# A change to a kernel

A Trainium2 kernel in raw Bass. Each change is traced through the code before it is run; then its result is given, and at the end why.

## The inputs

From the reference program:

~~~python
kernel_name = 'mk_xattn_ffn_d1_seqx_r4_c7e211'
~~~

The reference program's inputs, by name, type and shape:

~~~text
x: float32 [4, 512, 1024]
ctx_4096: float32 [4, 64, 1024]
L0_xattn_Wq: float32 [1536, 1024]
L0_xattn_Wk: float32 [384, 1024]
L0_xattn_Wv: float32 [384, 1024]
L0_xattn_Wo: float32 [1024, 1536]
L0_ffn_w_gate: float32 [2752, 1024]
L0_ffn_w_up: float32 [2752, 1024]
L0_ffn_w_down: float32 [1024, 2752]
~~~

## The kernel

This version passes the check below. Parts that the changes do not touch are left out, as marked.

~~~python
from contextlib import ExitStack
import concourse.bass as bass
from concourse import mybir
ALU = mybir.AluOpType
ACT = mybir.ActivationFunctionType
F32 = mybir.dt.float32
F16 = mybir.dt.float16
BF16 = mybir.dt.bfloat16
AX = mybir.AxisListType
P = 128
B = 4
T = 512
C = 64
S = T + C
D = 1024
KD = D // P
HD = 96
KV = 4
G = 4
H = KV * G
TT = T // P
ST = TT + 1
QC = 3
EPS = 1e-5
W_UP = 2.0 ** 6
O_UP = 2.0 ** 4
SCALE = float(HD) ** -0.5
NG = 3
NS = 4
EV = 16
I = 2752
QI = I // B
GU = 11
GU_LAST = 2 * QI - (GU - 1) * P
DN = 2
IC = -(-I // P)
I_LAST = I - (IC - 1) * P
QMAX = 127.0
S_MIN = 1e-8
MAGIC = 1.5 * 2.0 ** 23
TILES = B * TT
UNIT_STEPS = list(range(GU)) + [GU, GU + 2]
TURN_STEPS = [j + 1 for j in UNIT_STEPS[:GU]] + [j + 2 for j in UNIT_STEPS[GU:]]
NUNIT = GU + DN
def unit_shape(n):
    return (P if n < GU - 1 else GU_LAST, D) if n < GU else (P, I)
def unit_banks(n):
    return -(-unit_shape(n)[1] // 1024)
T_STEPS = (12, 13, 14, 15)
Q0_STEP = H + 2
STEPS = H + 3
PRO = [("T", t, h) for t in range(TT) for h in range(2)] + [("Q", 0, c) for c in range(QC)]
NPRO = len(PRO)
def opening():
    kv_uses = [("K", c, h) for c in range(QC) for h in range(2)] + [("V", s) for s in range(ST)]
    maxima = [("M", 0, g, t) for g in range(G) for t in range(ST)]
    uses = kv_uses[:2]
    for i, u in enumerate(kv_uses[2:]):
        few = (1, 1, 1, 1, 5, 4, 4, 3, 0)[i]
        uses += [u] + maxima[:few]
        maxima = maxima[few:]
        if u == ("V", 3):
            uses.append(("MT", 0))
    return uses
def max_uses(j):
    kv, g = j // G, j % G
    if g == 0 or kv + 1 >= KV:
        return []
    maxima = [("M", kv + 1, h, t) for h in range(G) for t in range(ST)]
    if g == 1:
        return list(zip(range(3, 10), maxima[:7]))
    if g == 2:
        return list(zip(range(2, 9), maxima[7:14]))
    return list(zip(range(0, 6), maxima[14:])) + [(7, ("MT", kv + 1))]
def bank_plan():
    uses = opening()
    for j in range(STEPS):
        uses += [u for _, u in max_uses(j)] + extra_uses(j)
    uses += wo_uses(KV - 1)
    return uses
def wo_uses(kv):
    return [("WO", kv, t, h) for h in range(2) for t in range(TT)]
def extra_uses(j):
    kv, g = j // G, j % G
    uses = []
    if g == 0 and kv + 1 < KV:
        uses += [("Q", kv + 1, c) for c in range(QC)]
    if g == 3 and kv in (1, 2):
        uses += wo_uses(kv - 1)
    if j in (H, H + 1):
        uses += wo_uses(KV - 2)[(j - H) * TT:(j - H + 1) * TT]
    uses += [("W", n, i) for n, at_step in enumerate(TURN_STEPS) if at_step == j for i in range(unit_banks(n))]
    if j in T_STEPS:
        uses += [("T", T_STEPS.index(j), h) for h in range(2)]
    if j == Q0_STEP:
        uses += [("Q", 0, c) for c in range(QC)]
    return uses
SPLITS = [("q", 2, 3), ("o", 0, 4), ("q", 3, 7), ("o", 1, 8), ("q", 0, 11), ("o", 2, 13),
          ("o_half", 0, H), ("o_half", 1, H + 1), ("q", 1, H + 2)]
NW0 = 4
HALF = QC * D // 2
def stage_plan():
    plan = []
    for j in range(STEPS):
        plan += [(s[:2], j) for s in SPLITS if s[2] == j]
        plan += [(("w", n), j) for n, at_step in enumerate(UNIT_STEPS) if at_step == j]
    return [p[0] for p in plan], [p[1] for p in plan]
STAGE, STAGE_STEP = stage_plan()
NW = len(STAGE)
assert NW % 2 == 0 and NW0 % 2 == 0
class Kept:
    def __init__(self, nc, ctx):
        def sb(name, shape, dt):
            return ctx.enter_context(nc.sbuf_tensor(name, shape, dt))
        self.ident = sb("ident", [P, P], F32)
        self.ident_b = sb("ident_b", [P, P], BF16)
        self.minus_half = sb("minus_half", [P, TT], F32)
        self.s_w = sb("s_w", [P, B * NUNIT], F32)
        self.w_first = sb("w_first", [P, 4 * QC * D], BF16)
        self.w_first_in = ctx.enter_context(nc.semaphore("w_first_in"))
        self.x2_out = ctx.enter_context(nc.semaphore("x2_out"))
def attention_phase(nc, x, ctxT, wqT, wkT, wvT, woT, w_gu, w_dn, x2, inv_d, gu_q, dn_q, kept):
    uses = bank_plan()
    at = {u: i for i, u in enumerate(uses)}
    NU = len(uses)
    with ExitStack() as ctx:
        def sb(name, shape, dt):
            return ctx.enter_context(nc.sbuf_tensor(name, shape, dt))
        def sem(name):
            return ctx.enter_context(nc.semaphore(name))
        def psum(name, shape, dt):
            return ctx.enter_context(nc.psum_tensor(name, shape, dt))
        ident, ident_b, minus_half = kept.ident, kept.ident_b, kept.minus_half
        s_w, w_first, w_first_in, x2_out = kept.s_w, kept.w_first, kept.w_first_in, kept.x2_out
        x_acc = sb("x_acc", [P, TT, D], F32)
        xc = sb("xc", [P, 2, D], F32)
        stats = sb("stats", [P, TT, 2, 6], F32)
        mean_var = sb("mean_var", [P, TT, 2], F32)
        var_eps = sb("var_eps", [P, TT], F32)
        rstd = sb("rstd", [P, TT], F32)
        xnT_hi = sb("xnT_hi", [P, KD, S], F16)
        xnT_lo = sb("xnT_lo", [P, KD, S], F16)
        ctx_in = sb("ctx_in", [P, KD, C], F32)
        w_in = sb("w_in", [P, 2, 3072], F32)
        wq_hi = sb("wq_hi", [P, 3072], F16)
        wq_lo = sb("wq_lo", [P, 3072], F16)
        wo_hi = sb("wo_hi", [P, 3072], F16)
        wo_lo = sb("wo_lo", [P, 3072], F16)
        wk_hi, wk_lo, wv_hi, wv_lo = [w_first[:, i * 3072:(i + 1) * 3072].bitcast(F16) for i in range(4)]
        q_hi = sb("q_hi", [P, 2, G, T], F16)
        q_lo = sb("q_lo", [P, 2, G, T], F16)
        k_hi = sb("k_hi", [P, KV, S], F16)
        k_lo = sb("k_lo", [P, KV, S], F16)
        v_sb = sb("v_sb", [P, ST, KV, HD + 1], F32)
        p_sb = sb("p_sb", [P, 2, ST, T], F32)
        o_hi = sb("o_hi", [P, 2, QC, T], F16)
# ... lines 157 to 169 left out
        m_row = sb("m_row", [P, T], F16)
        ps_g = [psum(f"ps_g{i}", [P, 512], F32) for i in range(NG)]
        ps_s = [psum(f"ps_s{i}", [P, 512], F32) for i in range(NS)]
        ps_o = psum("ps_o", [P, 512], F32)
# ... lines 174 to 208 left out
        m_in = sem("m_in")
        acc_done = sem("acc_done")
        reader = {"T": ev_lo, "K": ev_lo, "Q": ev_lo, "V": v_done, "M": mx_red, "MT": m_neg, "W": w_copied,
                  "WO": acc_done}
        split_kinds = ("T", "K", "Q")
        def kind_uses(kind):
            same = split_kinds if kind in split_kinds else (kind,)
            return [u for u in uses if u[0] in same]
        place = {u: kind_uses(u[0]).index(u) for u in uses}
        count = {kind: len(kind_uses(kind)) for kind in reader}
        NEV, NACC, NM = count["T"], count["WO"], count["M"]
        block = ctx.enter_context(nc.Block())
        def bank(b, u):
            return ps_g[(PRO.index(u) if b is None else at[u]) % NG]
        def filled(eng, b, u):
            eng.wait_ge(g_done, PRO.index(u) + 1 if b is None else b * NU + (NPRO + at[u] + 1))
        def split_no(b, u):
            return PRO.index(u) + 1 if b is None else b * NEV + (NPRO + place[u] + 1)
        def tile_no(b, t):
            return t if b is None else b * TT + (TT + t)
        def split_to(kind, k):
            if kind == "q":
                return wq_hi[:], wq_lo[:]
            cols = slice(k * HALF, (k + 1) * HALF) if kind == "o_half" else slice(0, 2 * HALF)
            return wo_hi[:, cols], wo_lo[:, cols]
        def staged(eng, b, n):
            eng.wait_ge(w_in_s[n % 2], (n // 2 + 1) * EV if b is None else b * (NW // 2 * EV) + (
                (NW0 // 2 + n // 2 + 1) * EV))
        def item_no(b, n):
            return n + 1 if b is None else b * NW + (NW0 + n + 1)
        @block.sync
        def _(sp):
            def load_stage(b, n):
                sp.wait_ge(w_out, item_no(b, n - 2))
                kind, k = STAGE[n]
                if kind == "w":
                    rows, cols = unit_shape(k)
                    src = (w_gu[bass.ds(b * (2 * QI) + k * P, rows), :] if k < GU
                           else w_dn[bass.ds(b * (DN * P) + (k - GU) * P, P), :])
                    sp.dma_start(w_in[0:rows, n % 2, 0:cols], src).then_inc(w_in_s[n % 2], EV)
                elif kind == "o_half":
                    sp.dma_start(w_in[:, n % 2, 0:HALF], woT[KV - 1, :, k * HALF:(k + 1) * HALF]).then_inc(
                        w_in_s[n % 2], EV)
                else:
                    sp.dma_start(w_in[:, n % 2, :], (wqT if kind == "q" else woT)[k]).then_inc(w_in_s[n % 2], EV)
            def store_tile(b, u):
                blocks = -(-unit_shape(u)[1] // P)
                last = ("W", u, unit_banks(u) - 1)
                sp.wait_ge(w_copied, b * count["W"] + (place[last] + 1))
                dst = gu_q[bass.ds(b * GU + u, 1)] if u < GU else dn_q[bass.ds(b * DN + (u - GU), 1)]
                sp.dma_start(dst.rearrange("o p c -> (o p) c"), w_t[:, 0:blocks * P]).then_inc(w_stored, EV)
            def load_tokens(b, t):
                if t >= 2:
                    filled(sp, b, ("T", t - 2, 1))
                elif b is not None:
                    sp.wait_ge(g_done, b * NU + NPRO)
                row = t * P if b is None else ((b + 1) % B) * T + t * P
                sp.dma_start(xc[:, t % 2, :], x[bass.ds(row, P), :]).then_inc(x_in[t % 2], EV)
            def sums_to_columns(b, j):
                sp.wait_ge(raw_done, b * H + (j + 2))
                sp.dma_start(sum_col[:], o_raw[HD:HD + 1, j % 2, :]).then_inc(sum_in, EV)
            def inverses_to_all(b, j):
                sp.wait_ge(inv_done, b * H + (j + 1))
                sp.dma_start(inv_d[j], inv_col[:]).then_inc(inv_out, EV)
                sp.wait_ge(inv_out, b * (H * EV) + (j + 1) * EV)
                sp.wait_ge(o_mul, b * H + (j + 2))
                sp.dma_start(inv_sum[0:HD, :], inv_d[j].rearrange("p i -> (p i)").partition_broadcast(HD)).then_inc(
                    inv_in, EV)
            sp.sem_inc(x2_out, EV)
            sp.sem_inc(w_stored, EV)
            load_tokens(None, 0)
            load_tokens(None, 1)
            sp.dma_start(w_in[:, 0, :], wqT[0]).then_inc(w_in_s[0], EV)
            sp.dma_start(ctx_in[:], ctxT[0]).then_inc(ctx_in_s, EV)
            load_tokens(None, 2)
            load_tokens(None, 3)
            sp.dma_start(w_in[:, 1, :], wkT).then_inc(w_in_s[1], EV)
            for n, w in ((2, wvT), (3, wqT[1])):
                sp.wait_ge(w_out, n - 1)
                sp.dma_start(w_in[:, n % 2, :], w).then_inc(w_in_s[n % 2], EV)
            with sp.Fori(0, B) as b:
                loaded = 2
                for n in range(loaded):
                    load_stage(b, n)
                for j in range(STEPS):
                    if 2 <= j < STEPS - 1:
                        inverses_to_all(b, j - 2)
                    while loaded < NW and STAGE_STEP[loaded] <= j:
                        load_stage(b, loaded)
                        loaded += 1
                    if j == T_STEPS[0] - 2:
                        load_tokens(b, 0)
                        load_tokens(b, 1)
                        sp.wait_ge(ctx_lo, b + 1)
                        sp.dma_start(ctx_in[:], ctxT[bass.ds((b + 1) % B, 1)].rearrange("o p k c -> (o p) k c")).then_inc(
                            ctx_in_s, EV)
                    for t in (2, 3):
                        if j == T_STEPS[t - 2] + 1:
                            load_tokens(b, t)
                    if 1 <= j <= H:
                        sums_to_columns(b, j - 1)
                    if loaded < NW and STAGE_STEP[loaded] <= j + 2 and loaded - 2 < sum(at <= j for at in STAGE_STEP) - 1:
                        load_stage(b, loaded)
                        loaded += 1
                    if j == 1:
                        sp.wait_ge(x2_out, b * (EV * 2) + EV)
                        sp.dma_start(x_acc[:], x[bass.ds(b * T, T), :].rearrange("(t p) d -> p t d", p=P)).then_inc(
                            acc_in, EV)
                    for u, at_step in enumerate(TURN_STEPS):
                        if at_step == j:
                            store_tile(b, u)
                for h in range(2):
                    sp.wait_ge(acc_done, b * NACC + (place[("WO", KV - 1, TT - 1, h)] + 2))
                    c = slice(h * 512, (h + 1) * 512)
                    sp.dma_start(x2[bass.ds(b * T, T), c].rearrange("(t p) d -> p t d", p=P), x_acc[:, :, c]).then_inc(
                        x2_out, EV)
            sp.wait_ge(w_stored, EV * NUNIT * B + EV)
            for i in range(2):
                sp.wait_ge(x_in[i], EV * (TT // 2) * (B + 1))
            sp.wait_ge(ctx_in_s, EV * (B + 1))
        @block.gpsimd
        def _(pool):
            nc.gpsimd.memset(minus_half[:], -0.5).then_inc(consts, 1)
            nc.gpsimd.memset(ident[:], 1.0).then_inc(consts, 1)
            pool.wait_ge(consts, 2)
            nc.gpsimd.affine_select(out=ident[:], in_=ident[:], pattern=[[-1, P]], compare_op=ALU.is_equal,
                                    fill=0.0, base=0, channel_multiplier=1).then_inc(consts, 1)
            pool.wait_ge(consts, 3)
            nc.gpsimd.tensor_copy(ident_b[:], ident[:]).then_inc(consts, 1)
            def power(b, t):
                pool.wait_ge(ln_st, tile_no(b, t) * 4 + 4)
                nc.gpsimd.tensor_tensor(rstd[:, t:t + 1], var_eps[:, t:t + 1], minus_half[:, t:t + 1],
                                        ALU.pow).then_inc(ln_pow, 1)
            for t in range(TT):
                power(None, t)
            with pool.Fori(0, B) as b:
                for t in range(TT):
                    power(b, t)
            pool.wait_ge(g_done, (B - 1) * NU + NPRO + at[("V", ST - 1)] + 1)
            pool.wait_ge(w_stored, EV * NUNIT + EV)
            nc.gpsimd.dma_start(w_first[:, 0:GU * D].rearrange("p (u c) -> p u c", u=GU),
                                gu_q[0:GU].rearrange("u p c -> p u c")).then_inc(w_first_in, EV)
        @block.tensor
        def _(pe):
            def claim(b, u):
                if b is None:
                    if PRO.index(u) >= NG:
                        pe.wait_ge(ev_lo, PRO.index(u) - NG + 1)
                elif at[u] >= NG:
                    v = uses[at[u] - NG]
                    before = {"WO": 1, "T": NPRO, "K": NPRO, "Q": NPRO}.get(v[0], 0)
                    pe.wait_ge(reader[v[0]], b * count[v[0]] + (place[v] + 1 + before))
                else:
                    pe.wait_ge(acc_done, b * NACC + 1)
                return bank(b, u)
            def three(o, pairs):
                for i, (l_hi, l_lo, r_hi, r_lo) in enumerate(pairs):
                    nc.tensor.matmul(o, l_hi, r_hi, start=(i == 0), stop=False)
                    nc.tensor.matmul(o, l_hi, r_lo, start=False, stop=False)
                    mm = nc.tensor.matmul(o, l_lo, r_hi, start=False, stop=(i == len(pairs) - 1))
                return mm
            def transposes(b, t, h):
                if h == 0:
                    pe.wait_ge(ln_y, tile_no(b, t) + 1)
                o = claim(b, ("T", t, h))
                for i in range(4):
                    c = (4 * h + i) * P
                    mm = nc.tensor.transpose(o[:, i * P:(i + 1) * P], xc[:, t % 2, c:c + P], ident[:])
                mm.then_inc(g_done, 1)
            def k_proj(b, q, h):
                o = claim(b, ("K", q, h))[:, 0:S // 2]
                s = slice(h * (S // 2), (h + 1) * (S // 2))
                ws = [slice(c * QC * P + q * P, c * QC * P + (q + 1) * P) for c in range(KD)]
                three(o, [(wk_hi[:, w], wk_lo[:, w], xnT_hi[:, c, s], xnT_lo[:, c, s])
                          for c, w in enumerate(ws)]).then_inc(g_done, 1)
            def v_proj(b, s):
                if s == 0:
                    pe.wait_ge(w_out, 3)
                rows = P if s < TT else C
                o = claim(b, ("V", s))[0:rows, 0:KV * HD]
                t = slice(s * P, s * P + rows)
                ws = [slice(c * KV * HD, (c + 1) * KV * HD) for c in range(KD)]
                three(o, [(xnT_hi[:, c, t], xnT_lo[:, c, t], wv_hi[:, w], wv_lo[:, w])
                          for c, w in enumerate(ws)]).then_inc(g_done, 1)
            def q_proj(b, kv, q):
                if b is None:
                    pe.wait_ge(w_out, 1)
                elif q == 0:
                    pe.wait_ge(w_out, item_no(b, -1 if kv == 1 else STAGE.index(("q", kv))))
                o = claim(b, ("Q", kv, q))
                ws = [slice(c * QC * P + q * P, c * QC * P + (q + 1) * P) for c in range(KD)]
                three(o[:], [(wq_hi[:, w], wq_lo[:, w], xnT_hi[:, c, 0:T], xnT_lo[:, c, 0:T])
                             for c, w in enumerate(ws)]).then_inc(g_done, 1)
            def max_scores(b, kv, g, t):
                if g == 0 and t == 0:
                    pe.wait_ge(ev_lo, split_no(b, ("Q", kv, QC - 1) if kv else ("K", 0, 1)))
                o = claim(b, ("M", kv, g, t))
                if t < TT:
                    mm = nc.tensor.matmul(o[:], q_hi[0:HD, kv % 2, g, t * P:(t + 1) * P], k_hi[0:HD, kv, 0:T],
                                          start=True, stop=True)
                else:
                    for i in range(TT):
                        mm = nc.tensor.matmul(o[:, i * C:(i + 1) * C], q_hi[0:HD, kv % 2, g, i * P:(i + 1) * P],
                                              k_hi[0:HD, kv, T:S], start=True, stop=True)
                mm.then_inc(g_done, 1)
            def max_rows(b, kv):
                o = claim(b, ("MT", kv))
                pe.wait_ge(mx_done, b * KV + (kv + 1))
                for t in range(TT):
                    mm = nc.tensor.transpose(o[0:G, t * P:(t + 1) * P], mx[:, t, :], ident[:])
                mm.then_inc(g_done, 1)
            def score_tile(b, j, t):
                kv, g = j // G, j % G
                if g == 0 and t == 0:
                    pe.wait_ge(m_in, b * (EV * KV) + (kv + 1) * EV)
                i = j * ST + t
                rows = P if t < TT else C
                pe.wait_ge(p_done, b * (H * ST) + (i + 1))
                o = ps_s[i % NS][0:rows, :]
                ks = slice(t * P, t * P + rows)
                nc.tensor.matmul(o, k_hi[0:HD + 1, kv, ks], q_hi[0:HD + 1, kv % 2, g, :], start=True, stop=False)
                nc.tensor.matmul(o, k_hi[0:HD, kv, ks], q_lo[0:HD, kv % 2, g, :], start=False, stop=False)
                nc.tensor.matmul(o, k_lo[0:HD, kv, ks], q_hi[0:HD, kv % 2, g, :], start=False,
                                 stop=True).then_inc(s_done, 1)
            def pv_tile(b, j, t):
                kv = j // G
                rows = P if t < TT else C
                if j == 0 and t == 0:
                    pe.wait_ge(v_done, b * ST + ST)
                if t == 0:
                    pe.wait_ge(raw_done, b * H + (j + 1))
                pe.wait_ge(p_done, b * (H * ST) + (NS + j * ST + t + 1))
                mm = nc.tensor.matmul(ps_o[0:HD + 1, :], v_sb[0:rows, t, kv, :], p_sb[0:rows, j % 2, t, :],
                                      start=(t == 0), stop=(t == ST - 1))
                if t == ST - 1:
                    mm.then_inc(pv_done, 1)
            def weight_transposes(b, u, g):
                rows, cols = unit_shape(u)
                o = claim(b, ("W", u, g)).bitcast(BF16)
                if g == 0:
                    pe.wait_ge(w_out, item_no(b, STAGE.index(("w", u))))
                for c in range(8 * g, min(8 * g + 8, -(-cols // P))):
                    w = min(P, cols - c * P)
                    at_c = (c - 8 * g) * P
                    mm = nc.tensor.transpose(o[0:w, at_c:at_c + rows], w_int[0:rows, c * P:c * P + w],
                                             ident_b[0:rows, 0:rows])
                mm.then_inc(g_done, 1)
            def out_proj(b, kv, t, h):
                if t == 0 and h == 0:
                    pe.wait_ge(o_lo_s, b * H + (kv + 1) * G)
                if t == 0 and (h == 0 or kv == KV - 1):
                    pe.wait_ge(w_out, item_no(b, STAGE.index(("o", kv) if kv < KV - 1 else ("o_half", h))))
                o = claim(b, ("WO", kv, t, h))
                ts = slice(t * P, (t + 1) * P)
                ws = [slice(h * HALF + c * 512, h * HALF + (c + 1) * 512) for c in range(QC)]
                three(o[:], [(o_hi[:, kv % 2, c, ts], o_lo[:, kv % 2, c, ts], wo_hi[:, w], wo_lo[:, w])
                             for c, w in enumerate(ws)]).then_inc(g_done, 1)
            step = {"T": transposes, "K": k_proj, "V": v_proj, "Q": q_proj, "M": max_scores, "MT": max_rows, "WO": out_proj, "W": weight_transposes}
            pe.sem_inc(pv_done, 2)
            pe.wait_ge(consts, 4)
            pe.wait_ge(dconsts, 2)
            for u in PRO:
                if u == ("Q", 0, 0):
                    pe.wait_ge(ev_lo, 2 * TT)
                step[u[0]](None, *u[1:])
            pe.wait_ge(ev_lo, NPRO)
            pe.wait_ge(w_out, 2)
            with pe.Fori(0, B) as b:
                pe.wait_ge(ev_lo, b * NEV + NPRO)
                pe.wait_ge(ctx_lo, b + 1)
                for u in opening():
                    step[u[0]](b, *u[1:])
                for j in range(STEPS):
# ... lines 482 to 489 left out
                    for u in extra_uses(j):
                        if u == ("Q", 0, 0):
                            pe.wait_ge(ev_lo, split_no(b, ("T", TT - 1, 1)))
                        step[u[0]](b, *u[1:])
                for u in wo_uses(KV - 1):
                    out_proj(b, *u[1:])
        q_pieces = {q: [(q, slice(0, HD), slice(0, HD)), (G - 1, slice(HD, P), slice(32 * q, 32 * q + 32))]
                    for q in range(QC)}
        def head_rows(t_sb, kv, g):
            return t_sb[0:HD, kv % 2, g, :] if g < QC else t_sb[HD:P, kv % 2, :, :]
        def tmp_rows(g):
            return o_tmp[0:HD, 0, :] if g < QC else o_tmp[HD:P, :, :]
        @block.scalar
        def _(act):
            DOWN = 1.0 / W_UP
            def w_split(hi, b, n):
                staged(act, b, n)
                nc.scalar.activation(hi, w_in[:, n % 2, 0:hi.shape[-1]], ACT.Copy, scale=W_UP).then_inc(w_up, 1)
            def query_hi(b, kv, q):
                u = ("Q", kv, q)
                filled(act, b, u)
                for head, rows, dst in q_pieces[q]:
                    ins = nc.scalar.activation(q_hi[dst, kv % 2, head, :], bank(b, u)[rows, :], ACT.Copy, scale=DOWN)
                ins.then_inc(ev_hi, 1)
            def neg_max(b, kv):
                u = ("MT", kv)
                filled(act, b, u)
                if kv:
                    act.wait_ge(m_in, b * (EV * KV) + kv * EV)
                nc.scalar.activation(m_row[0:G, :], bank(b, u)[0:G, :], ACT.Copy, scale=-1.0).then_inc(m_neg, 1)
                act.wait_ge(m_neg, b * KV + (kv + 1))
                nc.scalar.dma_start(q_hi[HD:HD + 1, kv % 2, :, :], m_row[0:G, :]).then_inc(m_in, EV)
            def copy_raw(b, j):
                act.wait_ge(pv_done, b * H + (j + 3))
                act.wait_ge(o_mul, b * H + (j + 1))
                nc.scalar.activation(o_raw[0:HD + 1, j % 2, :], ps_o[0:HD + 1, :], ACT.Copy).then_inc(raw_done, 1)
            def lift(b, u):
                rows, cols = unit_shape(u)
                act.wait_ge(w_small, b * (3 * NUNIT) + 3 * (u + 1))
                w = w_in[0:rows, STAGE.index(("w", u)) % 2, 0:cols]
                nc.scalar.activation(w, w, ACT.Copy, bias=MAGIC, scale=w_inv[0:rows, :]).then_inc(w_up, 1)
# ... lines 531 to 545 left out
            def exps(b, j, some):
                if 0 in some:
                    act.wait_ge(pv_done, b * H + (j + 1))
                for t in some:
                    rows = P if t < TT else C
                    i = j * ST + t
                    act.wait_ge(s_done, b * (H * ST) + (i + 1))
                    nc.scalar.activation(p_sb[0:rows, j % 2, t, :], ps_s[i % NS][0:rows, :], ACT.Exp,
                                         scale=SCALE).then_inc(p_done, 1)
            def out_hi(b, j):
                kv, g = j // G, j % G
                act.wait_ge(o_mul, b * H + (j + 3))
                if g == 0 and kv >= 2:
                    filled(act, b, ("WO", kv - 2, TT - 1, 1))
                nc.scalar.activation(head_rows(o_hi, kv, g), tmp_rows(g), ACT.Copy, scale=O_UP).then_inc(o_hi_s, 1)
            act.wait_ge(dconsts, 4)
            act.sem_inc(p_done, NS)
            act.sem_inc(raw_done, 1)
            def tokens_hi(b, t, h):
                u = ("T", t, h)
                filled(act, b, u)
                nc.scalar.activation(xnT_hi[:, 4 * h:4 * h + 4, t * P:(t + 1) * P],
                                     bank(b, u).rearrange("p (k n) -> p k n", k=4), ACT.Copy).then_inc(ev_hi, 1)
            def context_hi(n):
                act.wait_ge(ctx_in_s, n * EV)
                nc.scalar.activation(xnT_hi[:, :, T:S], ctx_in[:], ACT.Copy).then_inc(ctx_hi, 1)
            def keys_hi(b, q, h):
                u = ("K", q, h)
                filled(act, b, u)
                for head, rows, dst in q_pieces[q]:
                    ins = nc.scalar.activation(k_hi[dst, head, h * (S // 2):(h + 1) * (S // 2)],
                                               bank(b, u)[rows, 0:S // 2], ACT.Copy, scale=DOWN)
                ins.then_inc(ev_hi, 1)
            def values(b, s):
                rows = P if s < TT else C
                u = ("V", s)
                filled(act, b, u)
                nc.scalar.activation(v_sb[0:rows, s, :, 0:HD],
                                     bank(b, u)[0:rows, 0:KV * HD].rearrange("p (k d) -> p k d", k=KV),
                                     ACT.Copy, scale=DOWN).then_inc(v_done, 1)
            step = {"T": tokens_hi, "K": keys_hi, "V": values, "Q": query_hi, "MT": neg_max, "W": weights_out}
# ... lines 587 to 596 left out
            def split_slices(b, j):
                for kind, k, at_step in SPLITS:
                    if at_step == j:
                        if kind == "o" and k:
                            filled(act, b, ("WO", k - 1, TT - 1, 1))
                        elif kind == "o_half":
                            filled(act, b, ("WO", KV - 2, TT - 1, k))
                        w_split(split_to(kind, k)[0], b, STAGE.index((kind, k)))
            with act.Fori(0, B) as b:
# ... lines 606 to 608 left out
                for j in range(STEPS):
# ... lines 610 to 627 left out
                    for u in extra_uses(j):
                        if u[0] in step:
                            step[u[0]](b, *u[1:])
                    if j == T_STEPS[-1]:
                        context_hi(b + 2)
                    if j >= H:
                        split_slices(b, j)
        @block.vector
        def _(dve):
            DOWN = 1.0 / W_UP
            def w_split(hi, lo, b, n):
                dve.wait_ge(w_up, item_no(b, n))
                nc.vector.scalar_tensor_tensor(lo, w_in[:, n % 2, 0:hi.shape[-1]], W_UP, hi, ALU.mult,
                                               ALU.subtract).then_inc(w_out, 1)
            def low_part(b, u, lo, src, scale, hi):
                dve.wait_ge(ev_hi, split_no(b, u))
                nc.vector.scalar_tensor_tensor(lo, src, scale, hi, ALU.mult, ALU.subtract).then_inc(ev_lo, 1)
            def layernorm(b, t):
                first = tile_no(b, t) * 4
                dve.wait_ge(x_in[t % 2], (t // 2 + 1) * EV if b is None else b * (EV * TT // 2) + (
                    TT // 2 + t // 2 + 1) * EV)
                for h in range(2):
                    nc.vector.bn_stats(stats[:, t, h, :], xc[:, t % 2, h * 512:(h + 1) * 512]).then_inc(ln_st, 1)
                dve.wait_ge(ln_st, first + 2)
                dve.nop(nofuse=True)
                nc.vector.bn_aggr(mean_var[:, t, :], stats[:, t, :, :]).then_inc(ln_st, 1)
                dve.wait_ge(ln_st, first + 3)
                nc.vector.tensor_scalar(var_eps[:, t:t + 1], mean_var[:, t, 1:2], EPS, None, ALU.add).then_inc(ln_st, 1)
                dve.wait_ge(ln_pow, tile_no(b, t) + 1)
                nc.vector.tensor_scalar(xc[:, t % 2, :], xc[:, t % 2, :], mean_var[:, t, 0:1], rstd[:, t:t + 1],
                                        ALU.subtract, ALU.mult).then_inc(ln_y, 1)
            def tokens_lo(b, t, h):
                u = ("T", t, h)
                low_part(b, u, xnT_lo[:, 4 * h:4 * h + 4, t * P:(t + 1) * P],
                         bank(b, u).rearrange("p (k n) -> p k n", k=4), 1.0,
                         xnT_hi[:, 4 * h:4 * h + 4, t * P:(t + 1) * P])
            def context_lo(n):
                dve.wait_ge(ctx_hi, n)
                nc.vector.tensor_tensor(xnT_lo[:, :, T:S], ctx_in[:], xnT_hi[:, :, T:S], ALU.subtract).then_inc(
                    ctx_lo, 1)
            def keys_lo(b, q, h):
                s = slice(h * (S // 2), (h + 1) * (S // 2))
                u = ("K", q, h)
                dve.wait_ge(ev_hi, split_no(b, u))
                for head, rows, dst in q_pieces[q]:
                    ins = nc.vector.scalar_tensor_tensor(k_lo[dst, head, s], bank(b, u)[rows, 0:S // 2], DOWN,
                                                         k_hi[dst, head, s], ALU.mult, ALU.subtract)
                ins.then_inc(ev_lo, 1)
            def query_lo(b, kv, q):
                u = ("Q", kv, q)
                dve.wait_ge(ev_hi, split_no(b, u))
                for head, rows, dst in q_pieces[q]:
                    ins = nc.vector.scalar_tensor_tensor(q_lo[dst, kv % 2, head, :], bank(b, u)[rows, :], DOWN,
                                                         q_hi[dst, kv % 2, head, :], ALU.mult, ALU.subtract)
                ins.then_inc(ev_lo, 1)
            def max_part(b, kv, g, t):
                u = ("M", kv, g, t)
                filled(dve, b, u)
                if t < TT:
                    nc.vector.tensor_reduce(mx_parts[:, t, g, 0:1], bank(b, u)[:], AX.X, ALU.max).then_inc(mx_red, 1)
                else:
                    nc.vector.tensor_reduce(mx_parts[:, :, g, 1], bank(b, u)[:, 0:TT * C].rearrange(
                        "p (t c) -> p t c", t=TT), AX.X, ALU.max).then_inc(mx_red, 1)
                if t == TT and g == G - 1:
                    dve.wait_ge(mx_red, b * NM + (place[u] + 1))
                    nc.vector.tensor_reduce(mx[:], mx_parts[:], AX.X, ALU.max).then_inc(mx_done, 1)
            def invert(b, j):
                dve.wait_ge(sum_in, b * (H * EV) + (j + 1) * EV)
                nc.vector.reciprocal(inv_col[:], sum_col[:]).then_inc(inv_done, 1)
            def normalise(b, j):
                dve.wait_ge(inv_in, b * (H * EV) + (j + 1) * EV)
                if j:
                    dve.wait_ge(o_lo_s, b * H + j)
                if j % G < QC:
                    ins = nc.vector.tensor_tensor(tmp_rows(j % G), o_raw[0:HD, j % 2, :], inv_sum[0:HD, :], ALU.mult)
                else:
                    for c in range(QC):
                        r = slice(32 * c, 32 * c + 32)
                        ins = nc.vector.tensor_tensor(o_tmp[HD:P, c, :], o_raw[r, j % 2, :], inv_sum[r, :], ALU.mult)
                ins.then_inc(o_mul, 1)
            def tile_scale(b, u):
                rows, cols = unit_shape(u)
                s = s_now[0:rows, u:u + 1]
                first = b * (3 * NUNIT) + 3 * u
                n = STAGE.index(("w", u))
                staged(dve, b, n)
                nc.vector.tensor_reduce(w_amax[0:rows, :], w_in[0:rows, n % 2, 0:cols], AX.X, ALU.max,
                                        apply_absolute_value=True).then_inc(w_small, 1)
                dve.wait_ge(w_small, first + 1)
                if u == 0:
                    dve.wait_ge(s_kept, b + 1)
                nc.vector.tensor_scalar(s, w_amax[0:rows, :], 1.0 / QMAX, S_MIN, ALU.mult, ALU.max).then_inc(w_small, 1)
                dve.wait_ge(w_small, first + 2)
                nc.vector.reciprocal(w_inv[0:rows, :], s).then_inc(w_small, 1)
            def round_off(b, u):
                rows, cols = unit_shape(u)
                n = STAGE.index(("w", u))
                dve.wait_ge(w_up, item_no(b, n))
                nc.vector.tensor_scalar(w_int[0:rows, 0:cols], w_in[0:rows, n % 2, 0:cols], MAGIC, None,
                                        ALU.subtract).then_inc(w_out, 1)
            def out_lo(b, j):
                kv, g = j // G, j % G
                dve.wait_ge(o_hi_s, b * H + (j + 1))
                nc.vector.scalar_tensor_tensor(head_rows(o_lo, kv, g), tmp_rows(g), O_UP, head_rows(o_hi, kv, g),
                                               ALU.mult, ALU.subtract).then_inc(o_lo_s, 1)
            def add_out(b, kv, t, h):
                u = ("WO", kv, t, h)
                filled(dve, b, u)
                if kv == 0 and t == 0 and h == 0:
                    dve.wait_ge(acc_in, b * EV + EV)
                if kv:
                    dve.wait_ge(acc_done, b * NACC + (place[("WO", kv - 1, t, h)] + 2))
                xs = x_acc[:, t, h * 512:(h + 1) * 512]
                nc.vector.scalar_tensor_tensor(xs, bank(b, u)[:], 1.0 / (W_UP * O_UP), xs, ALU.mult,
                                               ALU.add).then_inc(acc_done, 1)
            nc.vector.memset(k_hi[HD:P, :, :], 1.0).then_inc(dconsts, 1)
            nc.vector.memset(v_sb[:, :, :, HD:HD + 1], 1.0).then_inc(dconsts, 1)
            nc.vector.memset(w_t[:].bitcast(F32), 0.0).then_inc(dconsts, 1)
            nc.vector.memset(s_now[:], 1.0).then_inc(dconsts, 1)
            dve.sem_inc(o_mul, 2)
            dve.sem_inc(acc_done, 1)
            dve.sem_inc(s_kept, 1)
            step = {"T": tokens_lo, "K": keys_lo, "Q": query_lo, "M": max_part, "WO": add_out}
            layernorm(None, 0)
            layernorm(None, 1)
            for t in range(TT):
                for h in range(2):
                    tokens_lo(None, t, h)
                if t == 1:
                    w_split(wq_hi[:], wq_lo[:], None, 0)
                if t + 2 < TT:
                    layernorm(None, t + 2)
            context_lo(1)
            w_split(wk_hi, wk_lo, None, 1)
            for u in PRO[2 * TT:]:
                step[u[0]](None, *u[1:])
            w_split(wv_hi, wv_lo, None, 2)
            w_split(wq_hi[:], wq_lo[:], None, 3)
            def split_slices(b, j):
                for kind, k, at_step in SPLITS:
                    if at_step == j:
                        w_split(*split_to(kind, k), b, STAGE.index((kind, k)))
            with dve.Fori(0, B) as b:
                for u in opening():
                    if u[0] in step:
                        step[u[0]](b, *u[1:])
                for j in range(STEPS):
                    maxima = [u for _, u in max_uses(j) if u[0] == "M"]
                    early = 4 if j % G == G - 1 else 0
                    for u in maxima[:early]:
                        max_part(b, *u[1:])
                    if j >= 3:
                        normalise(b, j - 3)
                    if 2 <= j <= H:
                        invert(b, j - 2)
                    if j in T_STEPS:
                        layernorm(b, T_STEPS.index(j))
                    mid = len(maxima) if early else 4
                    for u in maxima[early:mid]:
                        max_part(b, *u[1:])
                    if j - 1 in UNIT_STEPS[:GU]:
                        round_off(b, UNIT_STEPS.index(j - 1))
                    if j >= 3:
                        out_lo(b, j - 3)
                    for u in maxima[mid:]:
                        max_part(b, *u[1:])
                    if j - 1 in UNIT_STEPS[GU:]:
                        round_off(b, UNIT_STEPS.index(j - 1))
                    if j < H:
                        split_slices(b, j)
                    if j == H:
                        invert(b, H - 1)
                    for u in extra_uses(j):
                        if u[0] in step:
                            step[u[0]](b, *u[1:])
                    if j in UNIT_STEPS:
                        tile_scale(b, UNIT_STEPS.index(j))
                    if j == T_STEPS[-1]:
                        context_lo(b + 2)
                    if H <= j < STEPS - 1:
                        split_slices(b, j)
                for u in wo_uses(KV - 1):
                    add_out(b, *u[1:])
                dve.wait_ge(w_small, b * (3 * NUNIT) + 3 * NUNIT)
                nc.vector.tensor_copy(s_w[:, bass.ds(b * NUNIT, NUNIT)], s_now[:]).then_inc(s_kept, 1)
                split_slices(b, STEPS - 1)
def ffn_phase(nc, x2, gu_q, dn_q, kept, out):
    NR = 4
    QU = 3
    NUSE = QU * B
    TAIL = QI - 512
    with ExitStack() as ctx:
        def sb(name, shape, dt):
            return ctx.enter_context(nc.sbuf_tensor(name, shape, dt))
        def sem(name):
            return ctx.enter_context(nc.semaphore(name))
        def psum(name, shape, dt):
            return ctx.enter_context(nc.psum_tensor(name, shape, dt))
        ident_f, ident, minus_half = kept.ident, kept.ident_b, kept.minus_half
        s_w, w_first, w_first_in = kept.s_w, kept.w_first, kept.w_first_in
        w_gu0 = w_first[:, 0:GU * D].rearrange("p (u k c) -> p u k c", u=GU, k=KD)
        w_gu = sb("w_gu_sb", [P, (B - 1) * GU, KD, P], BF16)
        w_dn = sb("w_dn_sb", [P, B * DN, IC, P], BF16)
        s_gu = sb("s_gu", [P, B * GU, P], F32)
        s_dn = sb("s_dn", [P, D], F32)
        x_ln = sb("x_ln", [P, D], F32)
        x_res = sb("x_res", [P, D], F32)
        x_int = sb("x_int", [P, D], BF16)
        xT = sb("xT", [P, KD, P], BF16)
        g_sb = sb("g_sb", [P, 2, 512], F32)
        u_sb = sb("u_sb", [P, 2, 512], F32)
        h_sb = sb("h_sb", [P, I], F32)
        h_int = sb("h_int", [P, I], BF16)
        hT = sb("hT", [P, IC, P], BF16)
        stats = sb("stats2", [P, 2, 6], F32)
        mean_var = sb("mean_var2", [P, 2], F32)
        var_eps = sb("var_eps2", [P, 1], F32)
        rstd = sb("rstd2", [P, 1], F32)
        x_max = sb("x_max", [P, 1], F32)
        sx_next = sb("sx_next", [P, 1], F32)
        sx = sb("sx", [P, 1], F32)
# ... lines 849 to 880 left out
        NX = 9
        NH = 18
        NT = 4
        block = ctx.enter_context(nc.Block())
        NBC = (B * GU + B * DN) // 4
        def scale_unit(i):
            if i < B * GU:
                return i % GU, i // GU, P if i % GU < GU - 1 else GU_LAST
            return GU + (i - B * GU) % DN, (i - B * GU) // DN, P
        def gates_read(t, q, i):
            return t * NUSE + (NR + q * QU + (1 if i == 0 else 3))
        @block.sync
        def _(sp):
            def ln_tile(t):
                sp.wait_ge(x_q, t + 1)
                sp.dma_start(x_ln[:], x2[bass.ds(t * P, P), :]).then_inc(ln_in, EV)
            def res_tile(t):
                sp.wait_ge(out_s, t * EV + EV)
                sp.dma_start(x_res[:], x2[bass.ds(t * P, P), :]).then_inc(res_in, EV)
            def store(t):
                sp.wait_ge(r_done, t * 2 + 4)
                sp.dma_start(out[bass.ds(t * P, P), :], x_res[:]).then_inc(out_s, EV)
            sp.sem_inc(out_s, EV)
            sp.wait_ge(kept.x2_out, EV * 2 * B + EV)
            ln_tile(0)
# ... lines 906 to 922 left out
        def _(pool):
            def power(t):
                pool.wait_ge(x_small, t * NX + 4)
                nc.gpsimd.tensor_tensor(rstd[:], var_eps[:], minus_half[:, 0:1], ALU.pow).then_inc(x_pow, 1)
            power(0)
            power(1)
            with pool.Fori(0, TILES - 2) as t:
                power(t + 2)
        @block.tensor
        def _(pe):
            def bank_t(n, parity):
                pe.wait_ge(t_read, n + 1)
                return ps_t[parity]
            def x_transposes(t, n, parity):
                o = bank_t(n, parity)
                pe.wait_ge(x_q, t + 2)
                for c in range(KD):
                    mm = nc.tensor.transpose(o[:, c * P:(c + 1) * P], x_int[:, c * P:(c + 1) * P], ident[:])
                mm.then_inc(t_done, 1)
# ... lines 942 to 957 left out
            def h_transposes(t, n, g, parity=0):
                if g == 0:
                    pe.wait_ge(h_q, t + 1)
                o = bank_t(n + g, (parity + g) % 2)
                for c in range(8 * g, min(8 * g + 8, IC)):
                    w = min(P, I - c * P)
                    mm = nc.tensor.transpose(o[0:w, (c % 8) * P:(c % 8 + 1) * P], h_int[:, c * P:c * P + w], ident[:])
                mm.then_inc(t_done, 1)
# ... lines 966 to 990 left out
            def step(t, first=False):
                gates(t + 1, t * NT + 4, t * NT + 2)
                x_transposes(t + 2, t * NT + 5, 1)
                down(t, t * NT + 2, first)
# ... lines 995 to 1004 left out
        def _(act):
            def silu(t, q, i):
                w = 512 if i == 0 else TAIL
                act.wait_ge(gu_read, gates_read(t, q, i))
                g = g_sb[:, i, 0:w]
                nc.scalar.activation(g, g, ACT.Silu, scale=sx[:, 0:1]).then_inc(silu_done, 1)
            def x_copy(n, parity):
                act.wait_ge(t_done, n + 1)
                nc.scalar.activation(xT[:], ps_t[parity][:].rearrange("p (k r) -> p k r", k=KD), ACT.Copy).then_inc(
                    t_read, 1)
            def h_copy(n, g, parity=0):
                act.wait_ge(t_done, n + g + 1)
                src = ps_t[(parity + g) % 2]
                full = 8 if g < 2 else IC - 17
                ins = nc.scalar.activation(hT[:, 8 * g:8 * g + full, :],
                                           src[:, 0:full * P].rearrange("p (k r) -> p k r", k=full), ACT.Copy)
                if g == 2:
                    ins = nc.scalar.activation(hT[0:I_LAST, IC - 1, :], src[0:I_LAST, full * P:(full + 1) * P],
                                               ACT.Copy)
                ins.then_inc(t_read, 1)
            act.sem_inc(t_read, 2)
            for g in range(NBC):
                act.wait_ge(bc_done, g + 1)
# ... lines 1028 to 1041 left out
            def gates(t, n_h=None):
                for q in range(B):
                    for i in range(2):
                        silu(t, q, i)
                    if n_h is not None and q < 3:
                        h_copy(n_h, q)
# ... lines 1048 to 1058 left out
        def _(dve):
            def x_stats(t):
                s = t * NX
                dve.wait_ge(ln_in, t * EV + EV)
                for h in range(2):
                    nc.vector.bn_stats(stats[:, h, :], x_ln[:, h * 512:(h + 1) * 512]).then_inc(x_small, 1)
                dve.wait_ge(x_small, s + 2)
                dve.nop(nofuse=True)
                nc.vector.bn_aggr(mean_var[:], stats[:]).then_inc(x_small, 1)
                dve.wait_ge(x_small, s + 3)
                nc.vector.tensor_scalar(var_eps[:], mean_var[:, 1:2], EPS, None, ALU.add).then_inc(x_small, 1)
            def x_norm(t):
                s = t * NX
                dve.wait_ge(x_pow, t + 1)
                nc.vector.tensor_scalar(x_ln[:], x_ln[:], mean_var[:, 0:1], rstd[:], ALU.subtract,
                                        ALU.mult).then_inc(x_small, 1)
                dve.wait_ge(x_small, s + 5)
                nc.vector.tensor_reduce(x_max[:], x_ln[:], AX.X, ALU.max, apply_absolute_value=True).then_inc(x_small, 1)
                dve.wait_ge(x_small, s + 6)
                nc.vector.tensor_scalar(sx_next[:], x_max[:], 1.0 / QMAX, S_MIN, ALU.mult, ALU.max).then_inc(x_small, 1)
                dve.wait_ge(x_small, s + 7)
                nc.vector.reciprocal(x_inv[:], sx_next[:]).then_inc(x_small, 1)
            def x_quant(t, turned=None):
                s = t * NX
                dve.wait_ge(x_small, s + 8)
                nc.vector.tensor_scalar(x_ln[:], x_ln[:], x_inv[:], MAGIC, ALU.mult, ALU.add).then_inc(x_small, 1)
                dve.wait_ge(x_small, s + 9)
                if turned is not None:
                    dve.wait_ge(t_done, turned)
                nc.vector.tensor_scalar(x_int[:], x_ln[:], MAGIC, None, ALU.subtract).then_inc(x_q, 1)
# ... lines 1089 to 1103 left out
            def scales(q, u, nu):
                return s_gu[:, q * GU + u:q * GU + u + nu, :].rearrange("p u c -> p (u c)")
            def product(t, q, i):
                w = 512 if i == 0 else TAIL
                dve.wait_ge(silu_done, t * (2 * B) + (q * 2 + i + 1))
                dve.wait_ge(gu_read, t * NUSE + (NR + q * QU + 2 + i))
                nc.vector.tensor_tensor(h_sb[:, q * QI + i * 512:q * QI + i * 512 + w], g_sb[:, i, 0:w],
                                        u_sb[:, i, 0:w], ALU.mult).then_inc(h_small, 1)
            def quarter_max(t, q):
                dve.wait_ge(h_small, t * NH + (3 * q + 2))
                nc.vector.tensor_reduce(h_max4[:, q:q + 1], h_sb[:, q * QI:(q + 1) * QI], AX.X, ALU.max,
                                        apply_absolute_value=True).then_inc(h_small, 1)
# ... lines 1116 to 1147 left out
            def next_x_scale():
                nc.vector.tensor_copy(sx[:], sx_next[:]).then_inc(sx_set, 1)
            def next_h_scale():
                nc.vector.tensor_copy(sh[:], sh_next[:]).then_inc(sh_set, 1)
            def result(t):
                dve.wait_ge(sh_set, t + 1)
                for h in range(2):
                    c = slice(h * 512, (h + 1) * 512)
                    dve.wait_ge(d_done, t * 2 + (h + 1))
                    nc.vector.scalar_tensor_tensor(u_sb[:, h, :], ps_d[h][:], sh[:], s_dn[:, c], ALU.mult,
                                                   ALU.mult).then_inc(d_read, 1)
                    if h == 0:
                        dve.wait_ge(res_in, t * EV + EV)
                    dve.wait_ge(d_read, t * 2 + (h + 3))
                    nc.vector.tensor_tensor(x_res[:, c], u_sb[:, h, :], x_res[:, c], ALU.add).then_inc(r_done, 1)
            dve.sem_inc(x_q, 1)
            dve.sem_inc(gu_read, NR)
            dve.sem_inc(d_read, 2)
            dve.sem_inc(r_done, 2)
            x_stats(0)
            x_norm(0)
# ... lines 1169 to 1187 left out
def kernel_program(nc, x, ctxT, wqT, wkT, wvT, woT, w_gu, w_dn, out):
    x2 = nc.dram_tensor("x2", [B * T, D], F32).ap()
    gu_q = nc.dram_tensor("gu_q", [B * GU, P, KD * P], BF16).ap()
    dn_q = nc.dram_tensor("dn_q", [B * DN, P, IC * P], BF16).ap()
    inv_d = nc.dram_tensor("inv_d", [H, P, TT], F32).ap()
    with ExitStack() as ctx:
        kept = Kept(nc, ctx)
        attention_phase(nc, x, ctxT, wqT, wkT, wvT, woT, w_gu, w_dn, x2, inv_d, gu_q, dn_q, kept)
        ffn_phase(nc, x2, gu_q, dn_q, kept, out)
def kernel(**inputs):
# ... lines 1198 to 1204 left out
    rows = [[kv * G * HD + (c * HD + i if i < HD else 3 * HD + 32 * c + i - HD) for c in range(QC) for i in range(P)]
            for kv in range(KV)]
    chunked = lambda w: w.reshape(KD, P, -1).transpose(1, 0, 2).reshape(P, -1)
    arrays = {
# ... lines 1209 to 1221 left out
    args = [nc.dram_tensor(k, v.shape, _mybir.dt.float32, kind="ExternalInput").ap() for k, v in arrays.items()]
    o = nc.dram_tensor("out", [B * T, D], _mybir.dt.float32, kind="ExternalOutput").ap()
# ... lines 1224 to 1227 left out
~~~

## The check

Each version is built for the chip and then run in the instruction-level simulator with its race detector on. The run must end, and the outputs must be finite and agree with the reference within bounds. A version can fail by a data race, a semaphore race, a deadlock, NaN or inf, wrong values, a read of memory that it has not written, or a refusal by the build. The simulator fills memory that was never written with NaN and refuses most reads of bytes that still belong to an earlier tile.

## Change 1, to the kernel above

~~~diff
--- before.py
+++ after.py
@@ -46,7 +46,7 @@
     return (P if n < GU - 1 else GU_LAST, D) if n < GU else (P, I)
 def unit_banks(n):
     return -(-unit_shape(n)[1] // 1024)
-T_STEPS = (12, 13, 14, 15)
+T_STEPS = (12, 13, 15, 16)
 Q0_STEP = H + 2
 STEPS = H + 3
 PRO = [("T", t, h) for t in range(TT) for h in range(2)] + [("Q", 0, c) for c in range(QC)]
@@ -318,7 +318,7 @@
                         if at_step == j:
                             store_tile(b, u)
                 for h in range(2):
-                    sp.wait_ge(acc_done, b * NACC + (place[("WO", KV - 1, TT - 1, h)] + 2))
+                    sp.wait_ge(acc_done, b * NACC + (NG + place[("WO", KV - 1, TT - 1, h)] + 1))
                     c = slice(h * 512, (h + 1) * 512)
                     sp.dma_start(x2[bass.ds(b * T, T), c].rearrange("(t p) d -> p t d", p=P), x_acc[:, :, c]).then_inc(
                         x2_out, EV)
@@ -356,10 +356,10 @@
                         pe.wait_ge(ev_lo, PRO.index(u) - NG + 1)
                 elif at[u] >= NG:
                     v = uses[at[u] - NG]
-                    before = {"WO": 1, "T": NPRO, "K": NPRO, "Q": NPRO}.get(v[0], 0)
+                    before = {"WO": NG, "T": NPRO, "K": NPRO, "Q": NPRO}.get(v[0], 0)
                     pe.wait_ge(reader[v[0]], b * count[v[0]] + (place[v] + 1 + before))
                 else:
-                    pe.wait_ge(acc_done, b * NACC + 1)
+                    pe.wait_ge(acc_done, b * NACC + (NG - (NU - 1 - at[u]) % NG))
                 return bank(b, u)
             def three(o, pairs):
                 for i, (l_hi, l_lo, r_hi, r_lo) in enumerate(pairs):
@@ -736,7 +736,7 @@
                 if kv == 0 and t == 0 and h == 0:
                     dve.wait_ge(acc_in, b * EV + EV)
                 if kv:
-                    dve.wait_ge(acc_done, b * NACC + (place[("WO", kv - 1, t, h)] + 2))
+                    dve.wait_ge(acc_done, b * NACC + (NG + place[("WO", kv - 1, t, h)] + 1))
                 xs = x_acc[:, t, h * 512:(h + 1) * 512]
                 nc.vector.scalar_tensor_tensor(xs, bank(b, u)[:], 1.0 / (W_UP * O_UP), xs, ALU.mult,
                                                ALU.add).then_inc(acc_done, 1)
@@ -745,7 +745,7 @@
             nc.vector.memset(w_t[:].bitcast(F32), 0.0).then_inc(dconsts, 1)
             nc.vector.memset(s_now[:], 1.0).then_inc(dconsts, 1)
             dve.sem_inc(o_mul, 2)
-            dve.sem_inc(acc_done, 1)
+            dve.sem_inc(acc_done, NG)
             dve.sem_inc(s_kept, 1)
             step = {"T": tokens_lo, "K": keys_lo, "Q": query_lo, "M": max_part, "WO": add_out}
             layernorm(None, 0)
~~~

### Trace

1. Hunks in order.
 - `T_STEPS` (12,13,14,15)→(12,13,15,16): moves T uses in `extra_uses`, hence `uses`, `at` and `ps_g` banks; also `layernorm`, `context_hi`, `context_lo`.
 - x2 store wait: `place + 2` → `NG + place + 1`, on `acc_done`.
 - `claim`: "WO" offset 1 → `NG`; the first-three branch waits `b * NACC + (NG - (NU - 1 - at[u]) % NG)`.
 - `add_out`: `place + 2` → `NG + place + 1`.
 - Seed: `dve.sem_inc(acc_done, NG)`.

2. Sizes. K 6, V 5, M 80, MT 4, WO 32, Q 12, W 11+6=17, T 8 give NU = 164; NACC = 32. After n adds `acc_done` = 3+n. The use at place p in trip b is the (32b+p+1)-th add, so its value is 32b+p+4 = 32b+NG+p+1. The claim, `add_out` and store waits all give that. For the last h=1 tile, p=31: 35 at b=0, 131 at b=3. The offsets agree with the new seed.

3. Does the looser first-three claim free a bank early? The last uses 161, 162, 163 are WO and sit in banks 2, 0, 1. at=0: 163%3=1, wait 32b+2, so 32b-1 adds, covering use 162. at=1: 0, wait 32b+3, all adds. at=2: 161%3=2, wait 32b+1, covering use 161. VectorE is strict FIFO by the Trainium skill's TensorE page, and all increments after the seed come from its adds, so the counts name the right readers. At b=0 the waits are 2, 3, 1, met by the seed of 3; prologue readers are covered by `pe.wait_ge(ev_lo, b * NEV + NPRO)`.

4. Does K(0,0) of trip b+1, issued while the last add runs, expose another buffer? It reads `wk_hi` and `xnT`, whose T and context parts are covered by the `ev_lo` and `ctx_lo` waits at loop top. `keys_hi` overwrites `k_hi` only after `filled`, and matmuls complete in program order, so the old score reads are finished. `x_acc` is reloaded only after `sp.wait_ge(x2_out, ...)`, behind the stores. Closed.

5. Token loads with the new steps. SP issues t=0,1 at j=10, t=2 at 13, t=3 at 14, unchanged, since they use `T_STEPS[0]` and `T_STEPS[t - 2]`. t=2 waits T(0,1) from step 12, t=3 waits T(1,1) from 13. Norms now run at 15 and 16, after both loads. Next trip, `load_tokens(b, 0)` waits `b * NU + NPRO`, past T(3,1). `xc` reuse is ordered.

6. New bank order. Step 13: W11×3, T1×2. Step 15: W12×3, T2×2. Step 16: four WO(2,·,0), then T3×2. W(12,0) claims behind W(11,2), W(12,1) behind T(1,0), T(2,0) behind W(12,0), T(3,0) behind WO(2,1,0). Each wait is computed from `uses`, and ScalarE and VectorE walk the same `extra_uses`, so `place` matches their order. `weights_out` is partly left out; its call order is the printed one.

7. Can step 16 deadlock? VectorE: normalise(13), invert(14), layernorm 3, out_lo(13), invert(15), four adds, T3 low parts, `context_lo`, split o_half 0. PE needs `ln_y` of tile 3, produced before the adds; WO(2) needs `o_lo_s` 12, from out_lo(11) at step 14. T(3,0) waits for an add that precedes its own low part. Invert(15) needs `sums_to_columns(15)` at SP step 16; SP's preceding inverse for 14 needs `inv_done` 15 from the earlier invert and `o_mul` 16 from normalise(13), both ahead of layernorm 3. No cycle in the printed waits; parts of the PE and ScalarE step loops are left out.

8. Is `xnT` overwritten before its readers finish? The last Q read of trip b is Q(3,·) at j=8, and K/V reads are in the opening. T2, T3 and context writes at 15–16 follow `filled` T fills, later on PE. ScalarE runs `context_hi(b + 2)` after its T3 extras and before o_half; VectorE runs `context_lo` before its split. Same order on both engines. Q(0) at step 18 waits T(3,1)'s `ev_lo`; the next opening waits `ctx_lo`. The next `ctx_in` load waits `ctx_lo` too.

9. No new operand, buffer or shape appears. The riskiest access is K(0,0) writing bank 0 while the final WO add still reads bank 1; `pe.wait_ge(acc_done, b * NACC + (NG - (NU - 1 - at[u]) % NG))` closes it, since the banks differ. With no fault in the printed lines, the forecast is a pass; the remaining risk lies in unprinted lines that might use `T_STEPS` or `acc_done`.

Verdict before the run: it passes the check (chance of passing: 90 in 100).

### Result

The version passed the check.

## Why change 1 passed

A near version failed with a data race:

~~~text
PsumBankConflict: PSUM bank conflict (core 0): PE WRITE(ps_g0) and the earlier DVE READ(ps_g0) both use PSUM bank 0, partitions 0-31, and nothing orders them: the earlier instruction is DVE instruction #339 and engine PE is only synchronized with DVE instructions through #338.
[cut]
~~~

From that version to this one:

~~~diff
--- before.py
+++ after.py
@@ -360,5 +360,5 @@
                     pe.wait_ge(reader[v[0]], b * count[v[0]] + (place[v] + 1 + before))
                 else:
-                    pe.wait_ge(acc_done, b * NACC + (at[u] + 1))
+                    pe.wait_ge(acc_done, b * NACC + (NG - (NU - 1 - at[u]) % NG))
                 return bank(b, u)
             def three(o, pairs):
~~~

The most fragile place is the claim of the three banks carried from one trip into the next. `NU` is 164, and 164 % 3 is 2, so the bank order shifts at the loop edge: uses 161, 162 and 163, all "WO", sit in banks 2, 0 and 1.

With the seed `dve.sem_inc(acc_done, NG)`, `acc_done` is 3 plus the adds done. The kept line, `b * NACC + (NG - (NU - 1 - at[u]) % NG)`, gives 32b+2, 32b+3 and 32b+1 for uses 0, 1 and 2. Those need 32b-1, 32b and 32b-2 adds, each covering the last reader of that same bank.

The near version's `at[u] + 1` gives 32b+1, 32b+2 and 32b+3. Use 0 then needs only 32b-2 adds, so use 161 is read but bank 0's reader, use 162, is not covered. That fits the message: PE writes `ps_g0`, the unordered DVE read is #339, and PE is synchronized only through #338. These are likely the adds of uses 162 and 161; the message does not name them. By the same count use 1 is also early, for bank 1 (the part of the message shown does not name it).

The deciding rule, that two engines on one bank and quadrant must be ordered, is in the message and on the Trainium skill's PSUM page, which agree.

On a chip. No chip run of this version is shown, and a pass in the simulator leaves that open.

The trace in hindsight. The forecast was right. Step 3 decided it: it found uses 161, 162 and 163 in banks 2, 0 and 1, and matched the waits 32b+2, 32b+3 and 32b+1 to their readers. No step's argument is false, but step 6 calls `weights_out` partly left out, and none of its definition is printed. Step 6 leaned on that unprinted definition, and step 7 on left-out parts of the PE and ScalarE loops. The pass settles those two doubts for the simulator: no deadlock or misordered `place` was met.

To carry over. When a claim across a loop edge is loosened to one wait per rotating bank, work out the bank of each last use from the total modulo the bank count, and check that each wait counts up to the reader of that same bank, not just the same position in the order.
